# A change to a kernel

A Trainium2 kernel in Tile. Each change is traced through the code before it is run; then its result is given, and at the end why.

## The inputs

From the reference program:

~~~python
kernel_name = 'mk_conv_attn_hybrid_d2_conv_nhwc128_221a8e'
~~~

The reference program's inputs, by name, type and shape:

~~~text
x: float32 [4, 48, 48, 128]
L0_conv_in_proj_w: float32 [512, 128]
L0_conv_conv_w: float32 [256, 1, 3, 3]
L0_conv_conv_b: float32 [256]
L0_conv_x_proj_w: float32 [4, 40, 256]
L0_conv_dt_proj_w: float32 [4, 256, 8]
L0_conv_dt_proj_b: float32 [4, 256]
L0_conv_A_logs: float32 [1024, 16]
L0_conv_Ds: float32 [1024]
L0_conv_norm_g: float32 [256]
L0_conv_norm_b: float32 [256]
L0_conv_out_proj_w: float32 [128, 256]
L1_ffn_sigma: float32 [16]
L1_ffn_phi: float32 [4096, 16]
L1_ffn_M_u: float32 [4, 3, 128, 128]
L1_ffn_M_phi_plus: float32 [4, 16, 128, 128]
L1_ffn_M_phi_minus: float32 [4, 16, 128, 128]
L1_ffn_log_weights: float32 [4]
L1_ffn_gumbel: float32 [4]
~~~

## The kernel

This version passes the check below. Parts that the changes do not touch are left out, as marked.

~~~python
from contextlib import ExitStack
import concourse.bass as bass
import concourse.tile as tile
from concourse import mybir
from concourse.masks import make_identity
from concourse._compat import with_exitstack
F32 = mybir.dt.float32
AF = mybir.ActivationFunctionType
ALU = mybir.AluOpType
AX = mybir.AxisListType
PSUM = bass.MemoryType.PSUM
DRAM = bass.MemoryType.DRAM
P = 128
B, H, W, C = 4, 48, 48, 128
L = H * W
NJ = L // 256
D, NS, R, K = 256, 16, 8, 4
NH = D // P
CS = 384
SUB = 384
NT = L // P
G4, DL, C4, Q4 = 4, 32, 4, 4
KF = 16
NF = 4
LA = L // 2
LF = LA // 2
NM = (LF + P - 1) // P
KP = [min(P, LF - J * P) for J in range(NM)]
PIECES = [4, 4, 4, 4, 2]
SLOT = 2 * (LF + 1)
BLOCKS = [(0, 126, 0, 72), (126, 252, 1, 18), (252, 378, 2, 36), (378, 504, 3, 0), (504, 576, 3, 0)]
SHIFT = 55.0
LATER = 500
class Stage:
    def __init__(self, tc, name, side, **pools):
        self.es = ExitStack()
        for p, (bufs, space) in pools.items():
            setattr(self, p, self.es.enter_context(
                tc.tile_pool(name=f"{name}_{p}", bufs=bufs, side=side, space=space, reuse_waits="tile")))
    def close(self):
        self.es.close()
@with_exitstack
def hybrid_kernel(ctx: ExitStack, tc: tile.TileContext, a: dict, out: bass.AP):
    nc = tc.nc
    ctx.enter_context(tc.manual_schedule())
    wp = ctx.enter_context(tc.tile_pool(name="w", bufs=1, side="left"))
    keep = ctx.enter_context(tc.tile_pool(name="keep", bufs=1, side="left"))
    res = ctx.enter_context(tc.tile_pool(name="res", bufs=1, space=DRAM))
    dram = ctx.enter_context(tc.tile_pool(name="dram", bufs=3, space=DRAM))
    bank = {}
    ident = wp.tile([P, P], F32, name="ident")
    make_identity(nc, ident)
    mhalf = wp.tile([P, NT], F32, name="mhalf")
    nc.vector.memset(mhalf, -0.5)
    def load(name, shape, src):
        t = wp.tile(shape, F32, name=name)
        nc.scalar.dma_start(t, src)
        return t
# ... lines 59 to 63 left out
    A = load("A", [P, K, NH * G4, Q4], a["A_logs"])
# ... lines 65 to 68 left out
    owb = wp.tile([P, NH, C], F32, name="owb")
# ... lines 70 to 77 left out
    dsum = wp.tile([P, NH], F32, name="dsum")
# ... lines 79 to 81 left out
    gmean = wp.tile([P, C // 4, 4], F32, name="gmean")
# ... lines 83 to 88 left out
    dmean = wp.tile([P, P], F32, name="dmean")
    nc.vector.memset(dmean, 1.0 / D)
    nident = wp.tile([P, P], F32, name="nident")
    nc.vector.tensor_scalar_mul(nident, ident, -1.0)
    onerow = wp.tile([P, 1], F32, name="onerow")
# ... lines 94 to 97 left out
    csum = wp.tile([P, DL], F32, name="csum")
    nc.vector.tensor_reduce(csum, ident.rearrange("p (j c) -> p j c", j=DL), AX.X, ALU.add)
    shift = wp.tile([P, 1], F32, name="shift")
    nc.vector.memset(shift, -SHIFT)
    carry = wp.tile([P, NH, Q4, G4], F32, name="carry")
    none = wp.tile([P, G4], F32, name="none")
    nc.vector.memset(none, 0.0)
    zs = res.tile([NH, P, L], F32, name="zd")
    td = res.tile([L, C], F32, name="td")
    ud = res.tile([P, 4, 1 + LF], F32, name="ud")
    gd = res.tile([KF, P, 2, NF, C], F32, name="gd")
    mud = res.tile([P, NF, 3, C], F32, name="mud")
    fd = res.tile([KF, 3, 2, LF + P], F32, name="fd")
    xdd = [[res.tile([P, CS], F32, name=f"xdd{k}_{c}") for c in range(L // CS)] for k in range(2)]
    def tokens(x, J):
        n = PIECES[J]
        return x[512 * J:512 * J + P * n].rearrange("(j p) c -> p j c", j=n)
    def normed(x, d, eps, small, sq, name):
        k, m = x.shape[:2]
        s, v = [small.tile([P, 6], F32, tag=f"ln_{n}", name=f"ln_{n}{name}")[:k, :m] for n in "sv"]
# ... lines 118 to 128 left out
    def prologue(b, pool, mm_tile):
        tasks = []
        st = pool.tile([P, L // SUB, 6], F32, tag="gst", name=f"gst{b}")
        g = pool.tile([P, 5], F32, tag="gg", name=f"gg{b}")
        mv = pool.tile([P, 2], F32, tag="gmv", name=f"gmv{b}")
        xT = pool.tile([P, L], F32, tag="xT", name=f"xT{b}")
        xpad = pool.tile([P, H + 2, W + 2], F32, tag="xpad", name=f"xpad{b}")
        nc.gpsimd.memset(xpad, 0.0)
        xc = xcs[b] = [keep.tile([P, H, W], F32, tag=f"xc{h}", name=f"xc{b}_{h}") for h in range(NH)]
        rows, parts = SUB // W, SUB // P
        def cols(i):
            return slice(i * SUB, (i + 1) * SUB)
        xs = {}
        def load_x(i):
            if i < L // SUB:
                xs[i] = pool.tile([P, parts, C], F32, tag=f"tok{i % 4}", name=f"x{b}_{i}")
                nc.sync.dma_start(xs[i], a["x"][b, cols(i)].rearrange("(i p) c -> p i c", p=P))
        def enter(i):
            now = {}
            def pe():
                now["ps"] = mm_tile(f"tr{b}_{i}")
                for t in range(parts):
                    nc.tensor.transpose(now["ps"][:, t * P:(t + 1) * P], xs[i][:, t], ident)
            def rest():
                load_x(i + 4)
                nc.vector.tensor_copy(xT[:, cols(i)], now["ps"][:, :SUB])
                nc.vector.bn_stats(st[:, i], xT[:, cols(i)])
                if i == L // SUB - 1:
                    nc.vector.bn_aggr(mv, st)
            tasks.append((pe, rest, False))
        def mean():
            now = {}
            def pe():
                now["ps"] = mm_tile(f"gm{b}")
                nc.tensor.matmul(now["ps"][:, 0:1], gmean, mv[:, 0:1], start=True, stop=True)
            def rest():
                nc.vector.tensor_copy(g[:, 0:1], now["ps"][:, 0:1])
                nc.vector.tensor_tensor(g[:, 1:2], mv[:, 0:1], g[:, 0:1], ALU.subtract)
                nc.vector.scalar_tensor_tensor(g[:, 2:3], g[:, 1:2], g[:, 1:2], mv[:, 1:2], ALU.mult, ALU.add)
            tasks.append((pe, rest, True))
        def var():
            now = {}
            def pe():
                now["ps"] = mm_tile(f"gv{b}")
                nc.tensor.matmul(now["ps"][:, 0:1], gmean, g[:, 2:3], start=True, stop=True)
            def rest():
                nc.vector.tensor_scalar_add(g[:, 3:4], now["ps"][:, 0:1], 1e-5)
                nc.gpsimd.tensor_tensor(g[:, 3:4], g[:, 3:4], mhalf[:, 0:1], ALU.pow)
                for i in range(L // SUB):
                    nc.vector.tensor_scalar(xT[:, cols(i)], xT[:, cols(i)], g[:, 0:1], g[:, 3:4],
                                            ALU.subtract, ALU.mult)
            tasks.append((pe, rest, True))
        def proj(h, i, z):
            now = {}
            def pe():
                now["ps"] = mm_tile(f"ip{b}_{h}_{i}_{z}")
                nc.tensor.matmul(now["ps"][:, :SUB], win[:, z * D + h * P:z * D + (h + 1) * P], xT[:, cols(i)],
                                 start=True, stop=True)
            def rest():
                if z:
                    t = pool.tile([P, SUB], F32, tag=f"z{i % 2}", name=f"z{b}_{h}_{i}")
                    nc.scalar.activation(t, now["ps"][:, :SUB], AF.Tanh)
                    nc.vector.scalar_tensor_tensor(t, t, 1.0, now["ps"][:, :SUB], ALU.add, ALU.mult)
                    nc.sync.dma_start(zs[h, :, cols(i)], t)
                    return
                nc.scalar.copy(xpad[:, 1 + i * rows:1 + (i + 1) * rows, 1:W + 1],
                               now["ps"][:, :SUB].rearrange("p (r w) -> p r w", w=W))
            tasks.append((pe, rest, not (h or i or z)))
        def nothing():
            pass
        def taps(h):
            def tap(t):
                dy, dx = divmod(t, 3)
                x = xpad[:, dy:dy + H, dx:dx + W]
                if t == 0:
                    nc.vector.tensor_scalar(xc[h], x, cw[:, h, 0:1], cb[:, h:h + 1], ALU.mult, ALU.add)
                else:
                    nc.vector.scalar_tensor_tensor(xc[h], x, cw[:, h, t:t + 1], xc[h], ALU.mult, ALU.add)
            return [(nothing, lambda t=t: tap(t), t == 0) for t in range(9)]
        def silu(h):
            flat = xc[h].rearrange("p h w -> p (h w)")
            ts = {}
            def tanh(i):
                ts[i] = pool.tile([P, 2 * SUB], F32, tag=f"th{i % 2}", name=f"th{b}_{h}_{i}")
                nc.scalar.activation(ts[i], flat[:, 2 * i * SUB:2 * (i + 1) * SUB], AF.Tanh)
            def times(i):
                v = flat[:, 2 * i * SUB:2 * (i + 1) * SUB]
                nc.vector.scalar_tensor_tensor(v, ts[i], 1.0, v, ALU.add, ALU.mult)
            return [(lambda i=i: tanh(i), lambda i=i: times(i), i == 0) for i in range(3)]
        n = L // SUB
        for i in range(4):
            load_x(i)
        for i in range(n):
            enter(i)
        mean()
        var()
# ... lines 225 to 227 left out
        for h in range(NH):
            for i in range(n):
                proj(h, i, 1)
                zs_.append(tasks.pop())
        conv0 = taps(0)
        for i in range(9):
            tasks.append(conv0[i])
            tasks.append(zs_[i])
        for i in range(n):
            proj(1, i, 0)
            if i % 2:
                tasks.append(zs_[9 + i // 2])
                tasks.append(silu(0)[i // 2])
        tasks.extend(taps(1))
        tasks.extend(silu(1))
        return tasks
    def start_y(b):
        yaccs[b] = [keep.tile([P, H, W], F32, tag=f"ya{h}", name=f"ya{b}_{h}") for h in range(NH)]
        for h in range(NH):
            nc.vector.tensor_scalar_mul(yaccs[b][h], xcs[b][h], dsum[:, h:h + 1])
    def in_order(t, k, lo, n):
        if k % 2 == 0:
            return t[:, lo // W:(lo + n) // W, :]
        return t.rearrange("p h w -> p w h")[:, lo // H:(lo + n) // H, :]
    def mm_tile(name):
        pool, tag = bank["mm"]
        return pool.tile([P, 512], F32, tag=tag, name=name)
    class Chunk:
        def __init__(self, b, k, c):
            self.b, self.k, self.lo = b, k, c * CS
            self.name = f"{b}_{k}_{c}"
            self.bc, self.rep = {}, []
            self.rev = k >= 2
            self.first = c == (NCH - 1 if self.rev else 0)
            self.last = c == (0 if self.rev else NCH - 1)
            self.slot = CS if self.rev else 0
            self.at = slice(0, CS) if self.rev else slice(1, CS + 1)
        def scanned(self, g):
            lo, n = g * (CS + 1), CS + 1
            if self.rev:
                return slice(lo + n - 1, lo - 1 if lo else None, -1)
            return slice(lo, lo + n)
        def prep(self, pool):
            k, name, xc = self.k, self.name, xcs[self.b]
            xdd_ = xdd[k % 2][self.lo // CS]
            def rest(n=1):
                yield
                yield 0
                yield
                for i in range(3 * n - 3):
                    yield 0 if i % 3 == 1 else None
            if k >= 2:
                xd = self.xd = pool.xd.tile([P, CS], F32, tag="xd", name=f"xd{name}")
                nc.sync.dma_start(xd, xdd_)
            yield from rest(2)
            yield
            if k < 2:
                xd = self.xd = pool.xd.tile([P, CS], F32, tag="xd", name=f"xd{name}")
                ps = mm_tile(f"xp{name}")
                for h in range(NH):
                    nc.tensor.matmul(ps[:, :CS], xw[:, h, k, :], in_order(xc[h], k, self.lo, CS),
                                     start=(h == 0), stop=(h == NH - 1))
            yield 2 * CS if k < 2 else 0
            yield
            if k < 2:
                nc.scalar.activation(xd, ps[:, :CS], AF.Identity, bias=onerow)
            yield from rest()
            re = pool.one.tile([P, NH, 2, CS], F32, tag="re", name=f"re{name}")
            for h in range(NH):
                yield
                ps = mm_tile(f"dt{name}_{h}")
                nc.tensor.matmul(ps[:, :CS], dtw[:, k, h * P:(h + 1) * P], xd, start=True, stop=True)
                yield CS
                yield
                nc.scalar.copy(re[:, h, 0], ps[:, :CS])
                if h == 0:
                    if k < 2:
                        nc.sync.dma_start(xdd_, xd)
                    yield from rest()
            yield
            yield 0
            nc.scalar.activation(re[:, :, 0], re[:, :, 0], AF.Softplus)
# ... lines 310 to 312 left out
            d = dram.tile([NH, G4, DL, 2, CS], F32, tag="dtdu", name=f"dtdud{name}")
            def store(h):
                nc.sync.dma_start(d[h].rearrange("g j i t -> (g j) i t"), re[:, h])
            def load(h):
                rep = pool.rep.tile([P, G4, 2, CS], F32, tag="rep", name=f"rep{name}_{h}")
                for c in range(C4):
                    nc.sync.dma_start(rep[c::C4], d[h].rearrange("g j i t -> j g i t"))
                self.rep.append(rep)
            for h in range(NH):
                x = in_order(xc[h], k, self.lo, CS)
                dt, dx = [re[:, h, i].rearrange("p (r w) -> p r w", w=x.shape[2]) for i in range(2)]
                nc.vector.tensor_tensor(dx, dt, x, ALU.mult)
            yield
            yield
# ... lines 327 to 337 left out
        def fetch(self, i, pool):
            t = self.bc[i] = pool.one.tile([P, CS], F32, tag=f"bc{i}", name=f"bc{self.name}_{i}")
            src = xdd[self.k % 2][self.lo // CS]
            for c in range(C4):
                row = 64 * (self.k // 2) + 32 + 4 * i + c
                nc.sync.dma_start(t[c::C4], src[row].partition_broadcast(DL))
    class Unit:
        def __init__(self, ch, h, q):
            self.ch, self.h, self.q = ch, h, q
            self.name = f"{ch.name}_{h}_{q}"
            self.pool = (h, q) in POOLED
        def spread(self, ps):
            self.bt = ps.tile([P, 512], F32, tag="B", name=f"B{self.name}")
            nc.scalar.copy(self.bt[:, :CS], self.ch.bc[self.q])
        def enter(self, pool):
            full = self.full = pool.tile([P, G4, CS + 1], F32, tag="s", name=f"s{self.name}")
            s = self.s = full[:, :, self.ch.at]
            bt = self.ch.bc[self.q] if self.pool else self.bt[:, :CS]
            eng = nc.gpsimd if self.pool else nc.vector
            eng.tensor_tensor(s, self.ch.rep[self.h][:, :, 1], bt.unsqueeze(1).to_broadcast([P, G4, CS]), ALU.mult)
        def decay(self, g, dA):
            ch = self.ch
            if g == 0:
                nc.scalar.copy(self.full[:, :, ch.slot], none if ch.first else carry[:, self.h, self.q])
            nc.scalar.activation(dA[:, 1:CS + 1], ch.rep[self.h][:, g, 0], AF.Exp,
                                 scale=A[:, ch.k, self.h * G4 + g, self.q:self.q + 1])
        def scan(self, g, dA):
            ch = self.ch
            s = self.full.rearrange("p g t -> p (g t)")[:, ch.scanned(g)]
            nc.vector.tensor_tensor_scan(s, dA[:, CS + 1:0:-1] if ch.rev else dA[:, :CS + 1], s, 0.0,
                                         ALU.mult, ALU.add)
        def times_c(self):
            ch = self.ch
            if not ch.last:
                end = 0 if ch.rev else CS - 1
                nc.gpsimd.tensor_copy(carry[:, self.h, self.q].unsqueeze(2), self.s[:, :, end:end + 1])
            nc.gpsimd.tensor_tensor(self.s, self.s, ch.bc[Q4 + self.q].unsqueeze(1).to_broadcast([P, G4, CS]), ALU.mult)
        def sum_c(self, ps):
            ch = self.ch
            if self.q == 0:
                ch.y = ps.tile([P, 512], F32, tag="y", name=f"y{self.name}")
            for g in range(G4):
                nc.tensor.matmul(ch.y[g * DL:(g + 1) * DL, :CS], csum, self.s[:, g], start=(self.q == 0),
                                 stop=(self.q == Q4 - 1))
        def add_y(self):
            ch = self.ch
            v = in_order(yaccs[ch.b][self.h], ch.k, ch.lo, CS)
            nc.vector.tensor_tensor(v, v, ch.y[:, :CS].rearrange("p (r w) -> p r w", w=v.shape[2]), ALU.add)
    NCH = L // CS
    POOLED = ((0, 3), (1, 1), (1, 3))
    order = [(k, c) for k in range(K) for c in (range(NCH) if k < 2 else reversed(range(NCH)))]
    quads = [(h, q) for h in range(NH) for q in range(Q4)]
    STEPS = 15
    LEAD = 17
    FETCHED = range(2 * Q4)
    CHUNK_COLS = len(quads) * CS + 3 * CS
    def begin_scans(b, pool):
        chunks = [Chunk(b, k, c) for k, c in order]
        preps = [ch.prep(pool) for ch in chunks]
        for i in range(3 * STEPS):
            if next(preps[0]) is not None:
                yield
        for i in FETCHED:
            chunks[0].fetch(i, pool)
        for i in range(3 * (LEAD - len(quads))):
            if next(preps[1]) is not None:
                yield
        for i in range(3 * (LEAD - 2 * len(quads))):
            next(preps[2])
        yield chunks, preps
    def scans(b, chunks, preps, front, sp, back, work, work_cols):
        units = [Unit(ch, h, q) for ch in chunks for h, q in quads]
        total = len(chunks) * CHUNK_COLS + work_cols
        done = [0]
        def more(share):
            while done[0] < share * total:
                cols = next(work, None)
                if cols is None:
                    break
                done[0] += cols
        def enter(s):
            if s + 2 < len(units) and units[s + 2].pool:
                units[s + 2].enter(sp.s)
            if 0 <= s + 1 < len(units) and not units[s + 1].pool:
                units[s + 1].enter(sp.s)
        def decay(i):
            if i < G4 * len(units):
                units[i // G4].decay(i % G4, dAs[i % len(dAs)])
        def scan(s, g):
            i = G4 * s + g
            decay(i + len(dAs) - 1)
            units[s].scan(g, dAs[i % len(dAs)])
        def spread(s):
            if s < len(units) and not units[s].pool:
                units[s].spread(back.psB)
        def prepare(s):
            ci, j = divmod(s, len(quads))
            for c in range(ci + 1, ci + 4):
                if c < len(chunks) and 0 <= s - len(quads) * c + LEAD < STEPS:
                    done[0] += next(preps[c]) or 0
        def refill(s, i):
            if 0 <= s < len(units) and s // len(quads) + 1 < len(chunks):
                u, nxt = units[s], chunks[s // len(quads) + 1]
                if u.h == NH - 1:
                    nxt.fetch(i + u.q, front)
        pending = []
        dAs = [back.psa.tile([P, 512], F32, tag=f"dA{i}", name=f"dA{b}_{i}") for i in range(3)]
        for t in dAs:
            nc.vector.memset(t[:, 0:CS + 2:CS + 1], 0.0)
        spread(0)
        enter(-2)
        enter(-1)
        spread(1)
        for i in range(len(dAs) - 1):
            decay(i)
        for s in range(len(units) + 2):
            real = s < len(units)
            enter(s)
            prepare(s)
            if real:
                scan(s, 0)
            more((s + 0.25) / len(units))
            if 1 <= s <= len(units):
                units[s - 1].times_c()
            if real:
                scan(s, 1)
            if pending:
                pending.pop().add_y()
            prepare(s)
            more((s + 0.5) / len(units))
            spread(s + 2)
            if real:
                scan(s, 2)
            more((s + 0.75) / len(units))
            prepare(s)
            if real:
                scan(s, 3)
            refill(s - 2, Q4)
            refill(s + 1, 0)
            if s >= 2:
                units[s - 2].sum_c(back.psy)
                done[0] += CS
                if units[s - 2].q == Q4 - 1:
                    pending.append(units[s - 2])
            more((s + 1) / len(units))
        for u in pending:
            u.add_y()
        assert next(work, None) is None
    def epilogue(b, T, xn, xnT, tmp, pool, ps):
        yf = [t.rearrange("p h w -> p (h w)") for t in yaccs.pop(b)]
        zr, mu, o, sq, rd, lns, pt = {}, {}, {}, {}, {}, {}, {}
        var = ps.one.tile([P, 512], F32, tag="var", name=f"var{b}")
        def at(J):
            return slice(512 * J, 512 * J + P * PIECES[J])
        def load_z(J):
            n = P * PIECES[J]
            zr[J] = tmp.tile([P, NH, 512], F32, tag=f"zr{J}", name=f"zr{b}_{J}")
            nc.sync.dma_start(zr[J][:, :, :n], zs[:, :, at(J)].rearrange("h p t -> p h t"))
            nc.sync.dma_start(T[:, 4 * J:4 * J + PIECES[J]], tokens(a["x"][b], J))
        def means(J):
            n = P * PIECES[J]
            mu[J] = ps.two.tile([P, 512], F32, tag="mu", name=f"mu{b}_{J}")
            for h in range(NH):
                nc.tensor.matmul(mu[J][:, :n], dmean, yf[h][:, at(J)], start=(h == 0), stop=(h == NH - 1))
        def center(J):
            n = P * PIECES[J]
            sq[J] = tmp.tile([P, NH, 512], F32, tag=f"esq{J % 3}", name=f"sq{b}_{J}")
            for h in range(NH):
                v = yf[h][:, at(J)]
                nc.vector.tensor_tensor(v, v, mu[J][:, :n], ALU.subtract)
                nc.scalar.activation(sq[J][:, h, :n], v, AF.Square)
        def gate(J):
            n = P * PIECES[J]
            for h in range(NH):
                v = yf[h][:, at(J)]
                nc.vector.tensor_tensor(v, v, zr[J][:, h, :n], ALU.mult)
            nc.gpsimd.tensor_tensor(sq[J][:, 0, :n], sq[J][:, 0, :n], sq[J][:, 1, :n], ALU.add)
        def variance(J):
            n = PIECES[J]
            for j in range(n):
                nc.tensor.matmul(var[:, 4 * J + j:4 * J + j + 1], sq[J][:, 0, j * P:(j + 1) * P], dmean[:, 0:1],
                                 start=True, stop=True)
            rd[J] = tmp.tile([P, 4], F32, tag=f"rd{J}", name=f"rd{b}_{J}")[:, :n]
            nc.vector.tensor_scalar_add(rd[J], var[:, 4 * J:4 * J + n], 1e-5)
            nc.gpsimd.tensor_tensor(rd[J], rd[J], mhalf[:, :n], ALU.pow)
        def project(J, j0):
            n = PIECES[J]
            if j0 >= n:
                return
            o[J, j0] = p = ps.two.tile([P, 2, 2, C], F32, tag="o", name=f"op{b}_{J}_{j0}")
            for f in range(2):
                for i, (x, w) in enumerate(((yf, owg), ([zr[J][:, h] for h in range(NH)], owb))):
                    lo = 512 * J * (i == 0) + (j0 + f) * P
                    for h in range(NH):
                        nc.tensor.matmul(p[:, i, f], x[h][:, lo:lo + P], w[:, h],
                                         start=(h == 0), stop=(h == NH - 1))
        def add(J, j0):
            if j0 >= PIECES[J]:
                return
            p = o.pop((J, j0))
            for f in range(2):
                t = T[:, 4 * J + j0 + f]
                nc.vector.scalar_tensor_tensor(t, p[:, 0, f], rd[J][:, j0 + f:j0 + f + 1], t, ALU.mult, ALU.add)
            t = T[:, 4 * J + j0:4 * J + j0 + 2]
            nc.vector.tensor_tensor(t, t, p[:, 1], ALU.add)
        def norm(J):
            if J not in lns:
                n = PIECES[J]
                sq = pool.two.tile([P, 4, C], F32, tag="ln_sq", name=f"asq{b}_{J}")[:, :n]
                lns[J] = normed(T[:, 4 * J:4 * J + n], xn[:, 4 * J:4 * J + n], 1e-5, pool.two, sq, f"a{b}_{J}")
            next(lns[J], None)
        def turned(J):
            pt[J] = ps.two.tile([P, 512], F32, tag="tr", name=f"xtr{b}_{J}")
            for j in range(PIECES[J]):
                nc.tensor.transpose(pt[J][:, j * P:(j + 1) * P], xn[:, 4 * J + j], ident)
        def kept(J):
            nc.scalar.copy(xnT[:, at(J)], pt.pop(J)[:, :P * PIECES[J]])
            nc.gpsimd.memset(xn[:, 4 * J:4 * J + PIECES[J], C - 1:], 1.0)
# ... lines 556 to 559 left out
        for slot in range(len(PIECES) + len(stages) - 1):
# ... lines 561 to 564 left out
    def attention(b, T, xn, xnT, pool, tmp, ps):
        pieces = [0, 4, 1, 2, 3]
        slots = [(J, i) for J in pieces for i in range(NT)]
        es, po, tails = [], {}, []
        def values():
            J, i, e = es.pop(0)
            w = P * PIECES[J]
            if i == 0:
                po[J] = ps.two.tile([P, 512], F32, tag="o", name=f"o{b}_{J}")
            nc.tensor.matmul(po[J][:, :w], xn[:, i], e[:, :w], start=(i == 0), stop=(i == NT - 1))
            if i == NT - 1:
                tails.append(tail(b, J, T, po.pop(J), tmp, ps))
        for J, i in slots:
            w = P * PIECES[J]
            p = ps.two.tile([P, 512], F32, tag="mu", name=f"s{b}_{J}_{i}")
            nc.tensor.matmul(p[:, :w], xnT[:, i * P:(i + 1) * P], xnT[:, 512 * J:512 * J + w], start=True, stop=True)
            e = pool.four.tile([P, 512], F32, tag="e", name=f"e{b}_{J}_{i}")
            nc.scalar.activation(e[:, :w], p[:, :w], AF.Exp, bias=shift)
            es.append((J, i, e))
            if len(es) > 2:
                values()
            if tails and next(tails[0], True):
                tails.pop(0)
            yield
        while es:
            values()
        for t in tails:
            for _ in t:
                pass
    MIX_COLS = KF * 2 * NF * (NF + 1) * C
    ws = wp.tile([P, KF, NF], F32, name="ws")
    def weights(one):
        def load(name, shape, src):
            t = one.tile(shape, F32, name=name)
            nc.scalar.dma_start(t, src)
            return t
        lg = load("lg", [P, NF], a["log_weights"].partition_broadcast(P))
        gu = load("gu", [P, NF], a["gumbel"].partition_broadcast(P))
        sg = load("sg", [P, KF], a["sigma"].partition_broadcast(P))
        ph = load("ph", [KF, 2, 2, LF + P + 1], a["phi"])
        mu = load("mu", [P, NF, 3, C], a["M_u"].rearrange("i j d e -> d i j e"))
        for i in range(6):
            yield
        hard, wts = [one.tile([P, NF], F32, name=n) for n in ("hard", "wts")]
        m = one.tile([P, 2], F32, name="m")
        nc.vector.tensor_add(lg, lg, gu)
        nc.vector.tensor_reduce(m[:, 0:1], lg, AX.X, ALU.max)
        nc.vector.tensor_scalar(lg, lg, m[:, 0:1], None, ALU.subtract)
        nc.scalar.activation(lg, lg, AF.Exp)
        yield
        fc = one.tile([KF, 3, 2, LF + P], F32, name="fc")
# ... lines 616 to 622 left out
        yield
        nc.vector.tensor_reduce(m[:, 0:1], lg, AX.X, ALU.add)
        nc.vector.reciprocal(m[:, 0:1], m[:, 0:1])
        nc.vector.tensor_scalar_mul(lg, lg, m[:, 0:1])
        nc.vector.tensor_reduce(m[:, 0:1], lg, AX.X, ALU.max)
        nc.vector.tensor_scalar(hard, lg, m[:, 0:1], None, ALU.is_equal)
        nc.vector.memset(m[:, 1:2], 1.0)
        yield
        for i in range(NF):
            nc.vector.tensor_tensor(hard[:, i:i + 1], hard[:, i:i + 1], m[:, 1:2], ALU.mult)
            nc.vector.tensor_tensor(m[:, 1:2], m[:, 1:2], hard[:, i:i + 1], ALU.subtract)
        nc.vector.tensor_sub(wts, hard, lg)
        nc.vector.tensor_add(wts, wts, lg)
        yield
        quarter = one.tile([P, KF], F32, name="quarter")
        nc.vector.memset(quarter, 0.25)
        nc.gpsimd.tensor_tensor(sg, sg, quarter, ALU.pow)
        mum = one.tile([P, NF, 3, C], F32, name="mum")
        nc.vector.tensor_scalar_mul(mum[:, NF - 1], mu[:, 0], wts[:, 0:1])
        for i in range(1, NF):
            nc.vector.tensor_scalar_mul(mum[:, NF - 1 - i], mu[:, i], wts[:, i:i + 1])
            nc.vector.tensor_tensor(mum[:, NF - 1 - i], mum[:, NF - 1 - i], mum[:, NF - i], ALU.add)
            yield
        nc.scalar.dma_start(mud, mum)
        for i in range(NF):
            nc.vector.tensor_scalar_mul(ws[:, :, i], sg, wts[:, i:i + 1])
        zero = one.tile([P, 4, 1], F32, name="zero")
        nc.vector.memset(zero, 0.0)
        nc.scalar.dma_start(ud[:, :, 0:1], zero)
    def mixture(pool, ps):
        late = []
        banks = [0]
        def keep_(p, k, q):
            G = pool.two.tile([P, NF, C], F32, tag="Gm", name=f"Gm{k}_{q}")
            nc.scalar.copy(G, p)
            nc.sync.dma_start(gd[k, :, q], G)
        for k in range(KF):
            M = [pool.two.tile([P, NF, C], F32, tag=f"M{j}", name=f"M{j}_{k}") for j in range(2)]
            for t, src in zip(M, ("M_phi_plus", "M_phi_minus")):
                nc.sync.dma_start(t, a[src][:, k].rearrange("i d e -> d i e"))
            W = pool.two.tile([P, 2, NF, P], F32, tag="W", name=f"W{k}")
            for i in range(NF):
                nc.scalar.activation(W[:, 0, i], ident, AF.Copy, scale=ws[:, k, i:i + 1])
                nc.scalar.activation(W[:, 1, i], nident, AF.Copy, scale=ws[:, k, i:i + 1])
            yield 0
            for q in range(2):
                p = ps.psc.tile([P, NF, C], F32, tag=("x", "y")[banks[0] % 2], name=f"G{k}_{q}")
                banks[0] += 1
                for i in range(NF):
                    n = NF - i
                    for t in range(2):
                        nc.tensor.matmul(p[:, :n], W[:, q if t else 0, i],
                                         M[t][:, i].unsqueeze(1).to_broadcast([P, n, C]),
                                         start=(t == 0 and i == 0), stop=(t == 1 and i == NF - 1))
                        yield n * C
                if late:
                    keep_(*late.pop())
                late.append((p, k, q))
        keep_(*late.pop())
    def begin_stu(b):
        us[b] = (keep.tile([P, NM, 4, C], F32, tag="u", name=f"u{b}"),
                 keep.tile([P, NM, 2, C], F32, tag="us", name=f"us{b}"))
        for t in us[b]:
            nc.gpsimd.memset(t[KP[-1]:, NM - 1], 0.0)
    def tail(b, J, T, po, pool, ps):
        u, sums = us[b]
        n, k = PIECES[J], KP[J]
        T = T[:, 4 * J:4 * J + n]
        oT = pool.two.tile([P, 512], F32, tag="oT", name=f"oT{b}_{J}")
        nc.vector.tensor_copy(oT[:, :P * n], po[:, :P * n])
        yield
        p = ps.two.tile([P, 4, C], F32, tag="tr", name=f"otr{b}_{J}")[:, :n]
# ... lines 695 to 697 left out
        r, s = [pool.two.tile([P, 4], F32, tag=f"den{i}", name=f"den{i}_{b}_{J}")[:, :n] for i in range(2)]
        nc.vector.tensor_copy(r, p[:, :, C - 1])
        nc.vector.reciprocal(r, r)
        nc.vector.tensor_reduce(s, p[:, :, :C - 1], AX.X, ALU.add)
        nc.vector.tensor_tensor(s, s, r, ALU.mult)
        yield
        for j in range(n):
            t = T[:, j, :C - 1]
            nc.vector.scalar_tensor_tensor(t, p[:, j, :C - 1], r[:, j:j + 1], t, ALU.mult, ALU.add)
        nc.vector.tensor_tensor(T[:, :, C - 1], T[:, :, C - 1], s, ALU.subtract)
        yield
        nc.sync.dma_start(tokens(td, J), T)
        yield
        x = pool.one.tile([P, 4, C], F32, tag="tu", name=f"tu{b}_{J}")
# ... lines 712 to 714 left out
        sq = pool.one.tile([P, 4, C], F32, tag="sq", name=f"usq{b}_{J}")
        for _ in normed(x[:k], u[:k, J], 1e-5, pool.two, sq, f"u{b}_{J}"):
            yield
        nc.vector.tensor_tensor(sums[:k, J], u[:k, J, 0:2], u[:k, J, 2:4], ALU.add)
        yield
        p = ps.two.tile([P, 512], F32, tag="tr", name=f"utr{b}_{J}")[:, :4 * k]
# ... lines 721 to 723 left out
        uT = pool.two.tile([P, 4 * P], F32, tag="uT", name=f"uT{b}_{J}")[:, :4 * k]
        nc.scalar.copy(uT, p)
        yield
        nc.sync.dma_start(ud[:, :, 1 + P * J:1 + P * J + k], uT.rearrange("c (j p) -> c j p", j=4))
    STU_COLS = sum(KF * 12 * sum(hi - max(lo, J * P) for J in range((hi + P - 1) // P))
                   + (2 * KF + 3) * 4 * (hi - lo) + 4 * (hi - lo) for lo, hi, place, extra in BLOCKS)
    def stu(b, pool, ps, seeds):
# ... lines 731 to 733 left out
        late = []
        banks = {}
        seq = [(n, c) for n in range(len(items)) for c in (0, 2, 1)]
        def do_late(cols=None):
            if cols is not None and late:
                late[0][0] -= cols
            while late and (cols is None or late[0][0] <= 0):
                late.pop(0)[1]()
        def later(f):
            late.append([LATER, f])
        def slots(n):
            (lo, hi, place, extra), k = items[n]
            m = min(3, SLOT // (2 * (hi + 1)))
            return [(0, 2, 1)[i:i + m] for i in range(0, 3, m)]
        order = [(n, cs) for n in range(len(items)) for cs in slots(n)]
        place_of = {(n, c): i for i, (n, cs) in enumerate(order) for c in cs}
        def fetch():
            held = min((place_of[x] for x in seq[:3]), default=0)
            while nxt[0] < min(held + 4, len(order)):
                i, cs = order[nxt[0]]
                (lo, hi, place, extra), k = items[i]
                w = hi + 1
                t = pool.four.tile([P, SLOT], F32, tag="tt", name=f"tt{b}_{i}_{cs[0]}")
                t = t[:, :2 * len(cs) * w].rearrange("p (e i) -> p e i", i=w)
                row = fd[k, (0, 2, 1)[cs[0]], 0]
                nc.sync.dma_start(t, bass.AP(row.tensor, row.offset + LF - hi,
                                             [[1, P], [LF + P, 2 * len(cs)], [1, w]]))
                for j, x in enumerate(cs):
                    tts[i, x] = t[:, 2 * j:2 * j + 2]
                nxt[0] += 1
        def fetch_G(n):
            if n < len(items):
                (lo, hi, place, extra), k = items[n]
                m = 2 if extra else 1
                Gs[n] = pool.two.tile([P, 2, 2, C], F32, tag="G", name=f"G{b}_{n}")
                nc.sync.dma_start(Gs[n][:, :, :m], gd[k, :, :, place:place + m])
        def prime():
            for i in range(seeds):
                p = ps.psc.tile([P, 512], F32, tag="y", name=f"prime{b}_{i}")
                nc.tensor.matmul(p, ident, u[:, 0], start=True, stop=True)
        def conv(n, c):
# ... lines 775 to 779 left out
            if c == 0:
                banks[0] = ps.psc.tile([P, 512], F32, tag="x", name=f"cx{b}_{n}")
# ... lines 782 to 804 left out
        def taken(n, c, p, w):
            if c == 0:
                U[n] = pool.three.tile([P, 8 * P], F32, tag="U", name=f"U{b}_{n}")[:, :8 * w].rearrange(
                    "p (c g e m) -> p c g e m", c=2, g=2, e=2)
                banks[1] = ps.psc.tile([P, 512], F32, tag="y", name=f"cy{b}_{n}")
                nc.scalar.copy(banks[1][:, :4 * w].rearrange("p (e m) -> p e m", e=4),
                               p[:, :4 * (w + 1)].rearrange("p (e m) -> p e m", e=4)[:, :, 1:])
            elif c == 1:
                nc.scalar.copy(U[n][:, 0].rearrange("p g e m -> p (g e m)"), p[:, :4 * w])
            else:
                nc.scalar.copy(U[n][:, 1, 0], p[:, :2 * (w + 1)].rearrange("p (e m) -> p e m", e=2)[:, :, 1:])
                nc.scalar.copy(U[n][:, 1, 1].rearrange("p e m -> p (e m)"), p[:, 2 * w + 3:4 * w + 3])
        def begin(n):
            (lo, hi, place, extra), k = items[n]
            m = 2 if extra else 1
            now["x"] = pool.one.tile([P, 6, P], F32, tag="ux", name=f"ux{b}_{n}")
            nc.sync.dma_start(now["x"][:, 2:, :hi - lo], ud[:, :, 1 + lo:1 + hi])
            nc.sync.dma_start(now["x"][:, :2, :hi - lo], ud[:, 2:, lo:hi])
            now["mu"] = pool.one.tile([P, 2, 3, C], F32, tag="mue", name=f"mue{b}_{n}")
            nc.sync.dma_start(now["mu"][:, :m], mud[:, place:place + m])
            now["T", n] = pool.two.tile([P, 4, C], F32, tag="res", name=f"res{b}_{n}")
            nc.sync.dma_start(now["T", n][:hi - lo], td[4 * lo:4 * hi].rearrange("(p j) c -> p j c", j=4))
        def parts(w, extra):
            return ((0, extra, 0), (extra, w, 1)) if extra else ((0, w, 0),)
        def ar(n):
            (lo, hi, place, extra), k = items[n]
            w = hi - lo
            p = ps.psp.tile([P, 512], F32, tag="p", name=f"pr{b}_{n}")
            now["p"] = p = p[:, :4 * w].rearrange("p (f r m) -> p f r m", f=2, r=2)
            for v0, v1, x in parts(w, extra):
                for j in range(3):
                    src = now["x"][:, 2 - j:6 - j].rearrange("p (r f) m -> p f r m", f=2)
                    nc.tensor.matmul(p[:, :, :, v0:v1], now["mu"][:, x, j, :], src[:, :, :, v0:v1],
                                     start=(j == 0 and v0 == 0), stop=False)
            yield 3 * 4 * w
        def project(n):
# ... lines 841 to 843 left out
            for q in range(2):
                for v0, v1, x in parts(w, extra):
                    G = Gs[n][:, q, x, :]
# ... lines 847 to 850 left out
                    for g in range(2):
                        nc.tensor.matmul(p[:, 1 - g, :, v0:v1], G, U[n][:, ::-1 if g else 1, g, 1, v0:v1],
                                         start=False, stop=(k == KF - 1 and g == 1 and v1 == w))
                do_late(4 * w)
                if q == 0:
# ... lines 856 to 859 left out
        def kept(n, p, w):
            now["o"] = pool.one.tile([P, 512], F32, tag="o", name=f"o{b}_{n}")
            nc.scalar.copy(now["o"][:, :4 * w], p.rearrange("p f r m -> p (f r m)"))
        def end(n):
            (lo, hi, place, extra), k = items[n]
            w = hi - lo
            p = ps.psp.tile([P, 4, C], F32, tag="p", name=f"ot{b}_{n}")
            for f in range(2):
                for r in range(2):
                    i = 2 * f + r
                    nc.tensor.transpose(p[:w, 2 * r + f], now["o"][:, i * w:(i + 1) * w], ident)
            later(lambda: ended(n, p, lo, hi))
            yield 4 * w
        def ended(n, p, lo, hi):
            t = now.pop(("T", n - KF + 1))[:hi - lo]
            nc.vector.tensor_tensor(t, t, p[:hi - lo], ALU.add)
            nc.sync.dma_start(out[b, 4 * lo:4 * hi].rearrange("(p j) c -> p j c", j=4), t)
        fetch()
        prime()
        for n, (_, k) in enumerate(items):
# ... lines 880 to 888 left out
            for c in (2, 1):
                yield from conv(n, c)
            if n > 1 and k == 1:
                do_late()
                yield from end(n - 2)
# ... lines 894 to 900 left out
    SB = bass.MemoryType.SB
    BEGIN = 25
    def run(tasks, lag, other):
        open_ = []
        for pe, rest, after in tasks:
            next(other, None)
            while open_ and (after or len(open_) == lag):
                open_.pop(0)()
            pe()
            open_.append(rest)
        for rest in open_:
            rest()
        for _ in other:
            pass
    def begun(pieces):
        for x in pieces:
            pass
        return x
    def stu_alone(b, ps, seeds):
        pool = Stage(tc, f"s{b}", "right", one=(1, SB), two=(2, SB), three=(3, SB), four=(4, SB))
        yield from stu(b, pool, ps, seeds)
        pool.close()
    turn = Stage(tc, "p", "left", one=(1, SB))
    begin0 = Stage(tc, "pp", "right", mm=(4, PSUM))
    once = Stage(tc, "once", "right", one=(1, SB))
    bank["mm"] = begin0.mm, "t"
    run(prologue(0, turn.one, mm_tile), 3, weights(once.one))
    turn.close()
    once.close()
    front = Stage(tc, "f0", "left", one=(1, SB), xd=(3, SB), rep=(3, SB))
    first = begun(begin_scans(0, front))
    begin0.close()
    start_y(0)
    for b in range(B):
        sp = Stage(tc, f"h{b}", "left", s=(6, SB))
        ps = Stage(tc, f"b{b}", "right", psa=(1, PSUM), psy=(1, PSUM), psB=(1, PSUM), psc=(1, PSUM), psp=(1, PSUM))
        bank["mm"] = ps.psB, "B"
        if b == 0:
            mixed = Stage(tc, "m", "right", two=(2, SB))
            scans(b, *first, front, sp, ps, mixture(mixed, ps), MIX_COLS)
            mixed.close()
        else:
            scans(b, *first, front, sp, ps, stu_alone(b - 1, ps, 1), STU_COLS)
        ps.close()
        sp.close()
        front.close()
        turn = Stage(tc, f"t{b}", "left", one=(1, SB))
        back = Stage(tc, f"a{b}", "right", one=(1, SB), two=(2, SB), four=(4, SB))
        T = back.one.tile([P, NT, C], F32, tag="T", name=f"T{b}")
        xn = back.one.tile([P, NT, C], F32, tag="xn", name=f"xn{b}")
        xnT = back.one.tile([P, L], F32, tag="xnT", name=f"xnT{b}")
        begin_stu(b)
        more = b + 1 < B
        parts = [f for pe, rest, _ in (prologue(b + 1, turn.one, mm_tile) if more else []) for f in (pe, rest)]
        ps = Stage(tc, f"e{b}", "right", one=(1, PSUM), two=(2, PSUM))
        bank["mm"] = ps.one, "mm"
        at = attention(b, T, xn, xnT, back, back, ps)
        slots = NT * len(PIECES)
        for i, J in enumerate(epilogue(b, T, xn, xnT, turn.one, back, ps)):
            if i % 2 and parts:
                parts.pop(0)()
            if J is not None:
                for _ in range(PIECES[J]):
                    next(at)
                    slots -= 1
        share = len(parts) / (slots - BEGIN)
        left = len(parts)
        for i in range(slots - BEGIN):
            next(at)
            while len(parts) > left - share * (i + 1):
                parts.pop(0)()
        turn.close()
        if more:
            front = Stage(tc, f"f{b + 1}", "left", one=(1, SB), xd=(3, SB), rep=(3, SB))
            pieces = begin_scans(b + 1, front)
        first = None
        for i, _ in enumerate(at):
            if more and not first:
                first = next(pieces)
                if first:
                    start_y(b + 1)
        assert first or not more
        ps.close()
        back.close()
    ps = Stage(tc, "end", "right", psc=(2, PSUM), psp=(1, PSUM))
    for _ in stu_alone(B - 1, ps, 2):
        pass
    ps.close()
def kernel(**inputs):
# ... lines 990 to 998 left out
        at = 64 * (k // 2)
# ... lines 1000 to 1005 left out
    lay = {
# ... lines 1007 to 1011 left out
        "dt_proj_wT": dtw,
        "A_logs": i[l0 + "A_logs"].reshape(K, NH * G4, DL, Q4, C4).transpose(2, 4, 0, 1, 3).reshape(P, K, NH * G4, Q4),
        "Ds": i[l0 + "Ds"],
        "norm_g": i[l0 + "norm_g"],
# ... lines 1016 to 1027 left out
    for n, v in lay.items():
        arrays[f"in_{n}"] = v = np.ascontiguousarray(v)
        aps[n] = nc.dram_tensor(f"in_{n}", v.shape, mybir.dt.from_np(v.dtype), kind="ExternalInput").ap()
    out = nc.dram_tensor("out_0", (B, L, C), F32, kind="ExternalOutput").ap()
# ... lines 1032 to 1036 left out
~~~

## The check

Each version is built for the chip and then run in the instruction-level simulator with its race detector on. The run must end, and the outputs must be finite and agree with the reference within bounds. A version can fail by a data race, a semaphore race, a deadlock, NaN or inf, wrong values, a read of memory that it has not written, or a refusal by the build. The simulator fills memory that was never written with NaN and refuses most reads of bytes that still belong to an earlier tile. Tile gives a tile its slot at its first write; tiles of one tag take their slots in the order in which the code first writes them, while other ready work may be reordered; a deadlock over slots is found when the kernel is built.

## Change 1, to the kernel above

~~~diff
--- before.py
+++ after.py
@@ -249,9 +249,29 @@
         if k % 2 == 0:
             return t[:, lo // W:(lo + n) // W, :]
         return t.rearrange("p h w -> p w h")[:, lo // H:(lo + n) // H, :]
+    class Ring:
+        def __init__(self, pool, n, name):
+            self.t = pool.tile([P, n, 512], F32, tag="ring", name=name)
+            nc.vector.memset(self.t[:, :, 0:CS + 2:CS + 1], 0.0)
+            self.free = list(range(n))
+            self.held = []
+        def take(self):
+            return self.free.pop(0)
+        def body(self, i):
+            return self.t[:, i, 1:CS + 1]
+        def decays(self, i, rev):
+            return self.t[:, i, CS + 1:0:-1] if rev else self.t[:, i, :CS + 1]
+    def mm_hold():
+        if isinstance(bank["mm"], Ring):
+            bank["mm"].held.append(bank["mm"].take())
     def mm_tile(name):
+        if isinstance(bank["mm"], Ring):
+            return bank["mm"].body(bank["mm"].held[0])
         pool, tag = bank["mm"]
         return pool.tile([P, 512], F32, tag=tag, name=name)
+    def mm_done():
+        if isinstance(bank["mm"], Ring):
+            bank["mm"].free.append(bank["mm"].held.pop(0))
     class Chunk:
         def __init__(self, b, k, c):
             self.b, self.k, self.lo = b, k, c * CS
@@ -262,11 +282,6 @@
             self.last = c == (0 if self.rev else NCH - 1)
             self.slot = CS if self.rev else 0
             self.at = slice(0, CS) if self.rev else slice(1, CS + 1)
-        def scanned(self, g):
-            lo, n = g * (CS + 1), CS + 1
-            if self.rev:
-                return slice(lo + n - 1, lo - 1 if lo else None, -1)
-            return slice(lo, lo + n)
         def prep(self, pool):
             k, name, xc = self.k, self.name, xcs[self.b]
             xdd_ = xdd[k % 2][self.lo // CS]
@@ -280,6 +295,8 @@
                 xd = self.xd = pool.xd.tile([P, CS], F32, tag="xd", name=f"xd{name}")
                 nc.sync.dma_start(xd, xdd_)
             yield from rest(2)
+            if k < 2:
+                mm_hold()
             yield
             if k < 2:
                 xd = self.xd = pool.xd.tile([P, CS], F32, tag="xd", name=f"xd{name}")
@@ -291,15 +308,18 @@
             yield
             if k < 2:
                 nc.scalar.activation(xd, ps[:, :CS], AF.Identity, bias=onerow)
+                mm_done()
             yield from rest()
             re = pool.one.tile([P, NH, 2, CS], F32, tag="re", name=f"re{name}")
             for h in range(NH):
+                mm_hold()
                 yield
                 ps = mm_tile(f"dt{name}_{h}")
                 nc.tensor.matmul(ps[:, :CS], dtw[:, k, h * P:(h + 1) * P], xd, start=True, stop=True)
                 yield CS
                 yield
                 nc.scalar.copy(re[:, h, 0], ps[:, :CS])
+                mm_done()
                 if h == 0:
                     if k < 2:
                         nc.sync.dma_start(xdd_, xd)
@@ -346,26 +366,31 @@
             self.ch, self.h, self.q = ch, h, q
             self.name = f"{ch.name}_{h}_{q}"
             self.pool = (h, q) in POOLED
-        def spread(self, ps):
-            self.bt = ps.tile([P, 512], F32, tag="B", name=f"B{self.name}")
-            nc.scalar.copy(self.bt[:, :CS], self.ch.bc[self.q])
-        def enter(self, pool):
+            self.dA = {}
+        def spread(self, ring):
+            self.bt = ring.take()
+            nc.scalar.copy(ring.body(self.bt), self.ch.bc[self.q])
+        def enter(self, pool, ring):
             full = self.full = pool.tile([P, G4, CS + 1], F32, tag="s", name=f"s{self.name}")
             s = self.s = full[:, :, self.ch.at]
-            bt = self.ch.bc[self.q] if self.pool else self.bt[:, :CS]
+            bt = self.ch.bc[self.q] if self.pool else ring.body(self.bt)
             eng = nc.gpsimd if self.pool else nc.vector
             eng.tensor_tensor(s, self.ch.rep[self.h][:, :, 1], bt.unsqueeze(1).to_broadcast([P, G4, CS]), ALU.mult)
-        def decay(self, g, dA):
+            if not self.pool:
+                ring.free.append(self.bt)
+        def decay(self, g, ring):
             ch = self.ch
             if g == 0:
                 nc.scalar.copy(self.full[:, :, ch.slot], none if ch.first else carry[:, self.h, self.q])
-            nc.scalar.activation(dA[:, 1:CS + 1], ch.rep[self.h][:, g, 0], AF.Exp,
+            self.dA[g] = ring.take()
+            nc.scalar.activation(ring.body(self.dA[g]), ch.rep[self.h][:, g, 0], AF.Exp,
                                  scale=A[:, ch.k, self.h * G4 + g, self.q:self.q + 1])
-        def scan(self, g, dA):
+        def scan(self, g, ring):
             ch = self.ch
-            s = self.full.rearrange("p g t -> p (g t)")[:, ch.scanned(g)]
-            nc.vector.tensor_tensor_scan(s, dA[:, CS + 1:0:-1] if ch.rev else dA[:, :CS + 1], s, 0.0,
-                                         ALU.mult, ALU.add)
+            s = self.full[:, g, ::-1 if ch.rev else 1]
+            i = self.dA.pop(g)
+            nc.vector.tensor_tensor_scan(s, ring.decays(i, ch.rev), s, 0.0, ALU.mult, ALU.add)
+            ring.free.append(i)
         def times_c(self):
             ch = self.ch
             if not ch.last:
@@ -405,7 +430,7 @@
         for i in range(3 * (LEAD - 2 * len(quads))):
             next(preps[2])
         yield chunks, preps
-    def scans(b, chunks, preps, front, sp, back, work, work_cols):
+    def scans(b, chunks, preps, front, sp, back, ring, work, work_cols):
         units = [Unit(ch, h, q) for ch in chunks for h, q in quads]
         total = len(chunks) * CHUNK_COLS + work_cols
         done = [0]
@@ -417,19 +442,23 @@
                 done[0] += cols
         def enter(s):
             if s + 2 < len(units) and units[s + 2].pool:
-                units[s + 2].enter(sp.s)
+                units[s + 2].enter(sp.s, ring)
             if 0 <= s + 1 < len(units) and not units[s + 1].pool:
-                units[s + 1].enter(sp.s)
-        def decay(i):
-            if i < G4 * len(units):
-                units[i // G4].decay(i % G4, dAs[i % len(dAs)])
+                units[s + 1].enter(sp.s, ring)
+        wanted, issued = [], [0]
+        def fill(left=0):
+            while wanted and ring.free:
+                wanted.pop(0).spread(ring)
+            while len(ring.free) > left and issued[0] < G4 * len(units):
+                i = issued[0]
+                issued[0] += 1
+                units[i // G4].decay(i % G4, ring)
         def scan(s, g):
-            i = G4 * s + g
-            decay(i + len(dAs) - 1)
-            units[s].scan(g, dAs[i % len(dAs)])
+            fill()
+            units[s].scan(g, ring)
         def spread(s):
             if s < len(units) and not units[s].pool:
-                units[s].spread(back.psB)
+                wanted.append(units[s])
         def prepare(s):
             ci, j = divmod(s, len(quads))
             for c in range(ci + 1, ci + 4):
@@ -441,15 +470,12 @@
                 if u.h == NH - 1:
                     nxt.fetch(i + u.q, front)
         pending = []
-        dAs = [back.psa.tile([P, 512], F32, tag=f"dA{i}", name=f"dA{b}_{i}") for i in range(3)]
-        for t in dAs:
-            nc.vector.memset(t[:, 0:CS + 2:CS + 1], 0.0)
         spread(0)
+        fill(len(ring.free) - 1)
         enter(-2)
         enter(-1)
         spread(1)
-        for i in range(len(dAs) - 1):
-            decay(i)
+        fill(1)
         for s in range(len(units) + 2):
             real = s < len(units)
             enter(s)
@@ -666,7 +692,7 @@
                 nc.scalar.activation(W[:, 1, i], nident, AF.Copy, scale=ws[:, k, i:i + 1])
             yield 0
             for q in range(2):
-                p = ps.psc.tile([P, NF, C], F32, tag=("x", "y")[banks[0] % 2], name=f"G{k}_{q}")
+                p = ps.psc.tile([P, NF, C], F32, tag="x", name=f"G{k}_{q}")
                 banks[0] += 1
                 for i in range(NF):
                     n = NF - i
@@ -933,14 +959,14 @@
     start_y(0)
     for b in range(B):
         sp = Stage(tc, f"h{b}", "left", s=(6, SB))
-        ps = Stage(tc, f"b{b}", "right", psa=(1, PSUM), psy=(1, PSUM), psB=(1, PSUM), psc=(1, PSUM), psp=(1, PSUM))
-        bank["mm"] = ps.psB, "B"
+        ps = Stage(tc, f"b{b}", "right", psa=(1, PSUM), psy=(1, PSUM), psc=(1, PSUM), psp=(1, PSUM))
+        ring = bank["mm"] = Ring(ps.psa, 4 if b else 6, f"ring{b}")
         if b == 0:
             mixed = Stage(tc, "m", "right", two=(2, SB))
-            scans(b, *first, front, sp, ps, mixture(mixed, ps), MIX_COLS)
+            scans(b, *first, front, sp, ps, ring, mixture(mixed, ps), MIX_COLS)
             mixed.close()
         else:
-            scans(b, *first, front, sp, ps, stu_alone(b - 1, ps, 1), STU_COLS)
+            scans(b, *first, front, sp, ps, ring, stu_alone(b - 1, ps, 1), STU_COLS)
         ps.close()
         sp.close()
         front.close()
~~~

### Trace

1. The diff, hunk by hunk.
 - `Ring`: one PSUM tile `[P, n, 512]`, tag `ring`; columns 0 and 385 of each bank memset; Python lists `free` and `held`.
 - `mm_hold`, `mm_tile`, `mm_done`: prep products use ring banks instead of tag `B`.
 - `Chunk.scanned` removed; `prep` gets holds and dones.
 - `Unit.spread/enter/decay/scan`: bank indices from the ring, reversal by `self.full[:, g, ::-1]`.
 - `scans`: `fill`, `wanted` and `issued` replace the fixed three `dAs`.
 - `mixture`: the PSUM tag alternated `("x", "y")`; now always `"x"`.
 - Main loop: `psB` removed, ring of 6 banks for b=0 and 4 for b≥1.

2. PSUM space. For b=0: ring 6, psy `y` 1, psc `x` 1, psp has no tile in `mixture`: 8 banks. For b≥1: ring 4, psy 1, psc `x` and `y` 2, psp `p` 1: 8 banks. Both equal the 8 banks of the chip, and each 512-column fp32 row is exactly 2 KiB. It fits.

3. Shapes. `body` is columns 1..384 and the zeros stand at 0 and 385. Forward decays read 0..384; reversed `[CS + 1:0:-1]` reads 385..1, 385 elements. `self.full[:, g, ::-1]` covers the 385 elements that `scanned` gave. `ps[:, :CS]` of a 384-wide body is in bounds, a prep matmul stays inside one bank, and only columns 1..384 are overwritten, so the zeros survive. The matmul's `start=True` clears bits, not data, as the Trainium skill's PSUM page states. No fault here.

4. Can `held[0]` be read when empty, because a prep was begun under the tuple bank and continued under the ring? Count the yields: `rest(2)` gives 1..6; the hold precedes 7 and its done precedes 10; hold before 13, done before 16; hold before 19, done before 22. `begin_scans` advances preps[1] by 3*(17-8)=27 and preps[2] by 3. 27 is past 22 and 3 is before 7. No product is open at either handover, and preps[0] is past its products as well.

5. Can two holds overlap? A prep of chunk c runs with j = s-8c+17; holds fall at j=2, 4, 6 (first `prepare`), and dones at j=3, 5, 7 (first `prepare`). The neighbouring chunk is at j±8, where no hold lies in 8..14. At most one is held, so `held[0]` is the right one.

6. Can `take` meet an empty list? A `fill()` in each `scan` empties `free`, then `scan` appends one bank. At a first `prepare(s)` the bank of scan(s-1,3) is free, plus the spread bank that `enter(s)` returned if unit s+1 is not pooled. A hold takes one, so it never pops an empty list. Trips for ring 4: spread(0) leaves 3, enter(-1) returns to 4, spread(1) leaves 3, `fill(1)` issues decays 0 and 1. At s=0 enter returns one, free=2; scan(0,0) issues 2 and 3; scan(0,1) issues 4; scan(0,2) serves `wanted`, unit 2; scan(0,3) issues 5. At s=1 chunk 2 has j=2 and holds one of two; scan(1,0) issues 6. Every `self.dA.pop(g)` finds its entry.

7. Can a decay run ahead of its unit's `full`? For ring 6 at scan(s,3) the outstanding decays could reach 4s+8, which is unit s+2. If unit s+2 is not pooled, its spread was put in `wanted` before scan(s,2) and holds one bank, so decays stop at 4s+7. If it is pooled, `enter(s)` already made its `full`. Start: `fill(1)` after spread(1) issues decays 0..3 of unit 0, entered by enter(-1). At scan(0,0) decays 4 and 5 belong to unit 1, entered by enter(0). In order.
 The live `s` tiles run from unit s-2 to s+2, five of six slots. The `rep` of chunk c is finished by s=8c-3, before its first enter at 8c-1. `carry` for a unit was copied by `times_c` about seven units earlier.

8. Engines in the ring: ACT and PE write, DVE memsets the zeros and reads, and ACT evacuates, all legal for PSUM; pooled units still read SBUF `bc`. The ring is one tile, so its overlapping accesses get waits from the recorded history, including each reuse of a bank, except that two matmuls into one bank get queue order only. No unordered pair appears.

9. The mixture. `psc=(1, PSUM)` gives tag `x` one slot. The order of the code is:
 `p = ps.psc.tile(... tag="x" ...)`, eight matmuls into p, then `if late: keep_(*late.pop())`, then `late.append((p, k, q))`.
 First trip, G0_0: eight matmuls, `late` is empty, so nothing reads it; it is appended.
 Second trip, G0_1: its first matmul is its first write and needs the slot of `x`. G0_0 still holds it, since its last access is `nc.scalar.copy(G, p)` in `keep_`, which is written only after all eight matmuls of G0_1. Before the change G0_1 took `y` and the copy freed `x` for the third tile.

10. Could ACT run ahead to that copy and dissolve the wait? One group is 2*(4+3+2+1)*128 = 2560 columns. The total is 24*4224 + 81920 = 183296 over 192 units, about 955 a unit, of which about 427 are mixture columns, so a group spans about 6 units. G0_1 starts near s=6 and the copy of G0_0 comes near s=12. Between them, chunk 3 (start s=7) issues its `xp` matmul if k<2 (chunk 3 has k=0) at s=9 and the ACT `AF.Identity` activation at s=10. On PE that `xp` matmul stands behind the blocked G0_1 matmul, and matmuls start in program order. On ACT, a strict FIFO, the activation waits for `xp` and stands before the copy of G0_0. The cycle: G0_1 matmul → slot of G0_0 → ACT copy → ACT activation → `xp` matmul → G0_1 matmul. `ctx.enter_context(tc.manual_schedule())` keeps the written order. Even the loosest reading needs work moved across both queues, and the later groups repeat the pattern 30 more times.

11. Remaining places. For b≥1 `stu` uses `x` and `y` once each, as before; part of `conv` is left out, but the change does not touch it. `prime` with seeds 1 has its one `y` bank.

12. Weighing. The ring's bookkeeping, spaces and zeros close. The certain fault is the single-slot tag `x` against the deferred `keep_`: the second group needs a bank whose release is written after it. It is met in batch 0, while the schedule is being built, before any value could be wrong. The forecast is a deadlock over a slot, found by the build.

Verdict before the run: it deadlocks (chance of passing: 4 in 100).

### Result

The version deadlocked.

~~~text
DeadlockException: Deadlock detected!
Tile G0_1_678 (needed by I-679, InstMatmult from kernel.py::700) is waiting for a slot of tag 'x' of pool 'b0_psc' (bufs=1); all of that tag's slots are held by G0_0_582.
Tile bc0_0_1_5_770 (needed by I-771, InstDMACopy from kernel.py::363) is waiting for a slot of tag 'bc5' of pool 'f0_one' (bufs=1); all of that tag's slots are held by bc0_0_0_5_497.
If the tiles on a line above must be live at the same time, raise bufs= for their tag or give some of them another tag.
  line 1058, in kernel: with tile.TileContext(nc) as tc:
~~~

## Trying a fix

Step 9 found it: `G0_1_678` is the second group's tile, its first matmul is I-679, and `G0_0_582` holds the one `x` slot until `keep_`. The `bc5` line follows from the stalled queues. The copy must precede the next group's first matmul, which keeps the six-bank ring.

~~~diff
--- before.py
+++ after.py
@@ -693,4 +693,6 @@
             yield 0
             for q in range(2):
+                if late:
+                    keep_(*late.pop())
                 p = ps.psc.tile([P, NF, C], F32, tag="x", name=f"G{k}_{q}")
                 banks[0] += 1
@@ -702,6 +704,4 @@
                                          start=(t == 0 and i == 0), stop=(t == 1 and i == NF - 1))
                         yield n * C
-                if late:
-                    keep_(*late.pop())
                 late.append((p, k, q))
         keep_(*late.pop())
~~~

Each group is now copied out before the next group's first matmul is written, so every wait for the `x` slot points backward in the code. The last group still meets the final `keep_`. Column counts, tags and the eight banks stay the same. The remaining risk is a fault in the ring or in the left-out part of `conv`, which the early deadlock may have hidden; the printed bookkeeping closes, so a pass is likely. Chance of passing: 80 in 100.

The patched version passed the check.

The run confirms that copying each group out before the next one's first matmul cures the fault with all six ring banks kept; the patched version was not run on a chip. It gives up the overlap of a copy with the next group's matmuls. A second bank for the groups would keep that, at the price of a ring bank. "follows from the stalled queues" is only likely: its link is not shown.

## Why change 1 failed

With one slot, the next tile's first write waits for the last use of the tile that holds it; that use must not itself wait, through data or the order of a queue, for that write. Here the copy is written behind the write, and behind ACT work that waits for PE work behind it. The rule comes from the check's text on slots, the order from the code under `manual_schedule()`. Before the change, alternate tags protected these lines: a group's copy was written before a later group wanted the same tag.

On a chip. The build stops while the instructions are being ordered, so no program exists and nothing reaches a chip.

The trace in hindsight. The trace's forecast was right, and by the right cause; step 9 decided it.

One number in step 10 is false: "G0_1 starts near s=6". Before `sum_c` of s=4, fixed work is 768+384+768=1920 columns. The target at 4.75 units is about 4535, above 1920+2560=4480, so it starts at s=4. The average used there misses the late start of `sum_c`. The copy at s=12 recounts correctly. Step 10 is also wrong that a way out needs work moved across both queues: the copy reads only `G0_0`, so moving it ahead on ACT alone would free the slot. The written order does not allow that move.

The first result settles the doubt whether reordering could dissolve the wait. It does not show whether the ring's accesses are ordered or its values right. The patched version does: it keeps that code with rings of six and four banks, and passes.

To carry over. When a change leaves tiles fewer slots, as by merging alternating tags into one, check whether the last use of each tile is written before the first write that needs its slot, deferred copies included. If it is not, check whether that use waits, through data or queue order, for that write.
